# A change to a kernel

A Trainium2 kernel in raw Bass. Each change is traced through the code before it is run; then its result is given, and at the end why.

## The inputs

From the reference program:

~~~python
kernel_name = 'mk_adj_preln_d2_adj_256_64c5e9'
_drawn_inputs = setup_inputs
def setup_inputs(seed: int = 0):
    np.random.seed(seed)
    _w = jnp.asarray
    def _rec_inputs():
        import jax
        import jax.numpy as jnp
        _gk = jax.random.key(seed)
        x = -0.0002928 + 1 * jax.random.normal(jax.random.fold_in(_gk, 1), (8, 2048, 256), jnp.float32)
        _w = (1.0 + jnp.arange(2048, dtype=jnp.float32)) ** -0.5
        _w = _w / _w.mean()
        _pij = jnp.clip(0.00195312 * _w[:, None] * _w[None, :], 0.0, 1.0)
        _a = jax.random.uniform(jax.random.fold_in(_gk, 2), (8, 2048, 2048)) < _pij
        adj = _a.astype(jnp.int32)
        return x, adj
    x, adj = _rec_inputs()
    def _L0_gnn_setup():
        import jax, jax.numpy as jnp
        import numpy as np
        NEG_INF = -1000000000.0
        LEAKY_SLOPE = 0.2
        key = jax.random.key(seed)
        k1, k2, k3, k4, k5 = jax.random.split(key, 5)
        B, N, F_in, F_out = (8, 2048, 256, 256)
        x = jax.random.normal(k1, (B, N, F_in), dtype=jnp.float32)
        adj = jax.random.randint(k2, (B, N, N), 0, 2, dtype=jnp.int32)
        W = jax.random.normal(k3, (F_out, F_in), dtype=jnp.float32) * 0.05
        a_src = jax.random.normal(k4, (F_out,), dtype=jnp.float32) * 0.05
        a_dst = jax.random.normal(k5, (F_out,), dtype=jnp.float32) * 0.05
        return {'x': x, 'adj': adj, 'W': W, 'a_src': a_src, 'a_dst': a_dst}
    _L0_gnn_all = _L0_gnn_setup()
    _L0_gnn_in = {k: v for k, v in _L0_gnn_all.items() if k in ('W', 'a_src', 'a_dst', )}
    del _L0_gnn_all
    def _L1_gnn_setup():
        import jax, jax.numpy as jnp
        import numpy as np
        NEG_INF = -9000000000000000.0
        ALPHA = 0.2
        key = jax.random.key(seed)
        k1, k2, k3, k4 = jax.random.split(key, 4)
        B, N, C_IN, C_OUT, H = (8, 2048, 256, 256, 4)
        node_feats = jax.random.normal(k1, (B, N, C_IN), dtype=jnp.float32)
        adj_matrix = jax.random.randint(k2, (B, N, N), 0, 2, dtype=jnp.int32)
        eye = jnp.eye(N, dtype=jnp.int32)[None]
        adj_matrix = jnp.maximum(adj_matrix, eye)
        W = jax.random.normal(k3, (C_OUT, C_IN), dtype=jnp.float32) * (1.414 / np.sqrt(C_IN))
        b = jnp.zeros((C_OUT,), dtype=jnp.float32)
        a = jax.random.normal(k4, (H, 2 * (C_OUT // H)), dtype=jnp.float32) * 0.1
        return {'node_feats': node_feats, 'adj_matrix': adj_matrix, 'W': W, 'b': b, 'a': a}
    _L1_gnn_all = _L1_gnn_setup()
    _L1_gnn_in = {k: v for k, v in _L1_gnn_all.items() if k in ('W', 'b', 'a', )}
    del _L1_gnn_all
    return {
        "x": x,
        "adj": adj,
        "L0_gnn_W": _L0_gnn_in["W"],
        "L0_gnn_a_src": _L0_gnn_in["a_src"],
        "L0_gnn_a_dst": _L0_gnn_in["a_dst"],
        "L1_gnn_W": _L1_gnn_in["W"],
        "L1_gnn_b": _L1_gnn_in["b"],
        "L1_gnn_a": _L1_gnn_in["a"],
    }
def setup_inputs(seed=0):
    import zlib
    import numpy as np
    out = dict(_drawn_inputs(seed))
    spreads = {'L1_gnn_b': (0.0, 0.1)}
    factors = {}
    for name, (base, spread) in spreads.items():
        noise = np.random.default_rng([zlib.crc32(name.encode()), seed]).standard_normal(out[name].shape)
        drawn = base * np.exp(spread * noise) if base else spread * noise
        out[name] = jnp.asarray(drawn.astype(out[name].dtype))
    for name, factor in factors.items():
        out[name] = (out[name] * factor).astype(out[name].dtype)
    return out
~~~

## The kernel

This version passes the check below. Parts that the changes do not touch are left out, as marked.

~~~python
import concourse.bass as bass
from concourse import mybir
from contextlib import ExitStack
def gat_two_layers(nc: bass.Bass, x_in: bass.AP, adj: bass.AP, W0: bass.AP, a0_src: bass.AP, a0_dst: bass.AP,
                   W1: bass.AP, b1: bass.AP, a1: bass.AP, out: bass.AP):
    fp32, bf16, fp16 = mybir.dt.float32, mybir.dt.bfloat16, mybir.dt.float16
    u8, i8, u32, fp8 = mybir.dt.uint8, mybir.dt.int8, mybir.dt.uint32, mybir.dt.float8e4
    ALU, ACT, AX = mybir.AluOpType, mybir.ActivationFunctionType, mybir.AxisListType
    B, N, F = x_in.shape
    P = 128
    KC = F // P
    NJ = N // P
    CH = 4
    NC = NJ // CH
    CI = CH * P
    H = a1.shape[0]
    C = F // H
# ... lines 18 to 23 left out
    JG = 4
    G = NJ // JG
    HG = H * G
    BRING = 4
    CRING = 2
    CG = HG - G
    LEAD = 3
    CF = C + 1
    NS, NN = 3 * CF, 2 * CF
    ROWS = 2
    MARK = 64.0
    LOW = 2.0 ** 11
    LEAKY = 0.2
    EPS = 1e-5
    TINY = 1.2e-38
    CHUNKS = B * NC
    XSLOTS = 2 * NC
    MSLOTS = NC + 2
    def order(do_a, do_b, do_m, do_l):
        events = []
        for h in range(H):
            last = h == H - 1
            a = [("A", G * h + i) for i in range(G)] if do_a else [None] * G
            g = [("G", h, i) for i in range(G)] if do_b else [None] * G
            m = [("M", h, i) for i in range(2)] if do_m else [None] * 2
            load = [("L", 1 + (h + ROWS) // CH, (h + ROWS) % CH)] if (do_m if h + ROWS < CH else do_l) else []
# ... lines 50 to 63 stand in the diff
            if e[0] == "A":
                if nxt and nxt[0] == "G":
                    out_order += [("C0", nxt[2])] if nxt[1] == 0 else []
# ... lines 67 to 75 stand in the diff
    NR = CRING
    ctx = ExitStack()
    with ctx:
        def sb(name, shape, dt=fp32):
            return ctx.enter_context(nc.sbuf_tensor(name, shape, dt))
# ... lines 81 to 87 left out
        AT_NUMA = AT_C + CRING * JG * CI
        AT_NUMS = AT_NUMA + CH * (F + 1) * 4
# ... lines 90 to 97 left out
        numA = part(AT_NUMA, CH * (F + 1) * 4, fp32).rearrange("p (k e) -> p k e", k=CH)
        numS = part(AT_NUMS, CH * NS * 4, fp32).rearrange("p (k e) -> p k e", k=CH)
        numN = part(AT_NUMN, CH * NN * 4, fp32).rearrange("p (k e) -> p k e", k=CH)
        S1 = part(0, NJ * E1 * 4, fp32).rearrange("p (j e) -> p j e", j=NJ)
# ... lines 102 to 104 left out
        split = part(AT_NUMS, CH * H * CF * 4, fp32).rearrange("p (j e) -> p j e", e=CF)
# ... lines 106 to 108 left out
        xb = sb("xb", [P, XSLOTS, CH, F])
        S0 = sb("S0", [P, NJ, E0])
        Sw = sb("Sw", [P, NJ, H, 3, CF], bf16)
        Sv = sb("Sv", [P, NJ, H, 2, CF], fp16)
# ... lines 113 to 117 left out
        bias = sb("bias", [P, E1])
        ident = sb("ident", [P, P])
        identb = sb("identb", [P, P], bf16)
# ... lines 121 to 136 stand in the diff
        scale = sb("scale", [P, H])
        scale_inv = sb("scale_inv", [P, H])
        d_part = [sb("d_part0", [P, 1]), sb("d_part1", [P, H])]
# ... lines 140 to 148 left out
        alone = sb("alone", [P, NC, CH])
        denA = sb("denA", [P, CH])
        denB = sb("denB", [P, CH])
        accA = pb("accA", [P, CH, 512])
        accB = pb("accB", [P, 3, 512])
        misc_ps = pb("misc_ps", [P, 512])
# ... lines 155 to 166 stand in the diff
        def heads_view(L, col):
            if L == 0:
                return S0[:, :, F + col:F + col + 1]
            return S1.rearrange("p j (h e) -> p j h e", h=H)[:, :, :, C + col]
        def layer_index(ph, L):
            return 2 * ph if L == 0 else 2 * ph - 1
        def misc_before(kind, ph):
            first = 3 + NC
# ... lines 175 to 194 left out
        def wait(eng, s, value):
            if not isinstance(value, int) or value > 0:
                eng.wait_ge(s, value)
        def wait_alone(eng, s, value):
            wait(eng, s, value)
            eng.sem_inc(S["passed"], 1)
# ... lines 201 to 203 left out
                steps("A", STEP_A, 0, c)
# ... lines 205 to 207 left out
                    steps("AB", STEP_AB, ph, c)
            features("AB", B - 1)
            with eng.Fori(0, NC - 2) as c:
                steps("AB", STEP_AB, B - 1, c)
            steps("AB", STEP_AB_NEXT_LAST, B - 1, NC - 2)
            steps("AB", STEP_AB_LAST, B - 1, NC - 1)
            features("B", B)
            with eng.Fori(0, NC) as c:
                steps("B", STEP_B, B, c)
# ... lines 217 to 253 left out
        def _(pool):
            adj_view = adj.rearrange("b (q r p) n -> (b q) r p n", r=CH, p=P)
            def load_adj(q, r):
# ... lines 257 to 262 stand in the diff
                load_adj(0, r)
            pool.memset(half[:, :], 0.5)
            pool.memset(minus_half[:, :], -0.5)
            pool.memset(minus_one[:, :], -1.0)
# ... lines 267 to 274 left out
            last.then_inc(S["consts"], 1)
            pool.wait_ge(S["bound"], 1)
            pool.tensor_tensor(w_norm[:, :], w_norm[:, :], half[:, 0:KC], ALU.pow).then_inc(S["bound"], 1)
            pool.wait_ge(S["bound"], 4)
            pool.tensor_tensor(scale[:, :], scale_inv[:, :], minus_one[:, 0:H], ALU.pow).then_inc(S["bound"], 1)
            for r in range(ROWS, CH):
# ... lines 281 to 365 stand in the diff
                        xs = xb[:, (n + NC) % XSLOTS, :, h * C:(h + 1) * C]
                        ns, nn = numS[:, :, 0:CF], numN[:, :, 0:CF]
# ... lines 368 to 373 stand in the diff
                        done(0)
                        pool.tensor_tensor(nn, nn, low, ALU.add)
                        pool.tensor_tensor(ns, ns, numS[:, :, 2 * CF:3 * CF], ALU.add).then_inc(S["b_sum"], 1)
# ... lines 377 to 381 left out
                        pool.tensor_tensor(ns, ns, nn, ALU.add).then_inc(S["b_sum"], 1)
                        done(3)
                        pool.tensor_scalar(denB[:, :], ns[:, :, C], TINY, None, ALU.max).then_inc(S["b_sum"], 1)
# ... lines 385 to 392 left out
                        pool.tensor_tensor(xs, xs, ns[:, :, 0:C], ALU.add).then_inc(S["x2_ready"], 1)
# ... lines 394 to 397 left out
        def _(act):
            act.sem_inc(S["a_moved"], 1)
            act.sem_inc(S["b_moved"], 1)
# ... lines 401 to 427 left out
            def move_rb(misc, unit):
                act.wait_ge(S["misc_done"], misc + 1)
                nc.scalar.activation(Rb[:, unit, :], misc_ps[:, :], ACT.Copy).then_inc(S["misc_used"], 1)
            for r in range(CH):
                for half_ in range(2):
                    move_mask(0, r, half_)
# ... lines 434 to 444 stand in the diff
                    act.wait_ge(S["yt_turned"], f + 1)
                    wait(act, S["feat_done"], CH * (f - 1))
                    for k in range(KC):
                        nc.scalar.activation(yT[:, s, k, :], accA[:, k, :], ACT.Copy,
                                             accum_out=ysum[:, L, k, t:t + 1]).then_inc(S["yt_ready"], 1)
                def move_features(t):
                    for k in range(CH):
                        g = CH * (NC * layer_index(ph, 0) + t) + k
                        act.wait_ge(S["feat_done"], g + 1)
                        nc.scalar.activation(S0[:, CH * t + k, :], accA[:, 2 + k % 2, 0:E0], ACT.Copy)\
                            .then_inc(S["feat_moved"], 1)
                def exps(L):
                    i = layer_index(ph, L)
                    act.wait_ge(S["chain"], 4 * i + 4)
                    nc.scalar.activation(v[L][:, :, :], dd[L][:, :, :], ACT.Exp, scale=LEAKY)\
                        .then_inc(S["exp_ready"], 1)
                    if L == 1:
                        nc.scalar.activation(wv[:, :, :], dd[1][:, :, :], ACT.Exp)
                    nc.scalar.activation(w[L][:, :, :], dd[L][:, :, :], ACT.Exp, scale=1 - LEAKY)
                    col = slice(H, H + 1) if L == 0 else slice(0, H)
                    nc.scalar.activation(R[:, :, col], ss[L][:, :, :], ACT.Exp, scale=-(1 - LEAKY))\
# ... lines 466 to 471 stand in the diff
                    norm(1, 0)
                    move_yt(1, 0)
                    wait(act, S["x1_ready"], NC * ph + 1)
                    norm(1, 1)
                    for t in range(1, NC):
# ... lines 477 to 479 left out
                        elif kind == "AB":
                            norm(0, 0)
                if kind == "A":
                    norm(0, 0)
                if kind == "B":
# ... lines 485 to 490 stand in the diff
                move_yt(0, 1)
                norm(0, 2)
# ... lines 493 to 496 left out
                norm(0, 3)
                move_features(1)
                if kind == "AB":
# ... lines 500 to 512 stand in the diff
                first_r = True
                def compare(i):
                    h, g, slot = i // G, i % G, i % CRING
                    if g == 0:
                        act.wait_ge(S["misc_used"], rb_for(kind, ph, c, h))
                    skipped = 0 if i - CRING >= G else G
                    act.wait_ge(S["n_ready"], HG * (n - NC) + (NR + i - CRING + 1 - skipped))
                    for jj in range(JG):
                        last = nc.scalar.activation(cmp[:, slot, jj, :], Rb[:, h, :], ACT.Sign,
                                                    bias=w[1][:, JG * g + jj, h:h + 1], scale=-1.0)
                    last.then_inc(S["c_ready"], 1)
                for e in events:
# ... lines 525 to 533 left out
                            act.wait_ge(S["tile_ready"], NJ * n + NJ)
# ... lines 535 to 540 left out
                    elif e[0] == "G":
                        i = G * e[1] + e[2] + LEAD
                        if G <= i < HG:
                            compare(i)
# ... lines 545 to 552 stand in the diff
                        h = e[1]
                        act.wait_ge(S["bits_free"], HG * (n - NC) + (BRING + G * h + G))
                        act.wait_ge(S["x2_ready"], H * (n - NC) + (h + 1))
# ... lines 556 to 562 left out
        def _(pe):
# ... lines 564 to 608 left out
            def features(kind, ph):
                def turn_y(L, t):
                    f, s = NC * layer_index(ph, L) + t, t % 2
                    wait(pe, S["yt_ready"], 2 * f)
                    for k in range(CH):
                        pe.wait_ge(S["y_ready"], CH * f + (k + 1))
# ... lines 615 to 617 left out
                    last.then_inc(S["yt_turned"], 1)
                def feats(L, t):
                    f, s = NC * layer_index(ph, L) + t, t % 2
                    pe.wait_ge(S["yt_ready"], 2 * f + 2)
                    for k in range(CH):
                        g = CH * f + k
                        wait(pe, S["feat_moved"], g - 1)
                        for kc in range(KC):
                            last = nc.tensor.matmul(accA[:, 2 + k % 2, 0:COLS[L]], yT[:, s, kc, k * P:(k + 1) * P],
                                                    WT[L][:, kc, :], start=kc == 0, stop=kc == KC - 1)
                        last.then_inc(S["feat_done"], 1)
                def turn_max(L):
                    i, m = layer_index(ph, L), misc_before_layer(kind, ph, L)
                    pe.wait_ge(S["chain"], 4 * i + 1)
                    wait(pe, S["misc_used"], m)
                    wait(pe, S["mask_ready"], turned_before(kind, ph))
# ... lines 634 to 637 left out
                def mean(L):
# ... lines 639 to 673 left out
                if kind == "AB":
                    first_r(1, (2, 3))
                feats(0, 3)
# ... lines 677 to 683 stand in the diff
                turned = 2 * CH * CHUNKS if kind == "B" else 2 * CH * n + 2 * CH
                first_r = True
                for e in events:
                    if e[0] == "A":
# ... lines 688 to 693 stand in the diff
                                                    S0[:, j, 0:F + 1], start=j == 0, stop=j == NJ - 1)
# ... lines 695 to 704 stand in the diff
                            j = JG * g + jj
                            for k in range(CH):
# ... lines 707 to 729 left out
        def _(dve):
            dve.sem_inc(S["tile_free"], RING)
            dve.sem_inc(S["bits_free"], BRING)
            dve.sem_inc(S["n_ready"], NR)
            dve.wait_ge(S["w_loaded"], 16 * (6 + 2 * H))
            nc.vector.tensor_tensor(squares, Wn[:, 1, :, :], Wn[:, 1, :, :], ALU.mult).then_inc(S["setup"], 1)
# ... lines 736 to 738 left out
            nc.vector.tensor_reduce(w_norm[:, :], squares, AX.X, ALU.add).then_inc(S["bound"], 1)
            dve.wait_ge(S["bound"], 2)
            nc.vector.scalar_tensor_tensor(out=f_bound[:, :], in0=w_norm[:, :], scalar=float(F) ** 0.5,
                                           in1=b_abs[:, :], op0=ALU.mult, op1=ALU.add).then_inc(S["bound"], 1)
            dve.wait_ge(S["prep_t"], 4 * KC + 2)
            nc.vector.tensor_reduce(scale_inv[:, :], accA[:, 3, 0:F].rearrange("p (h c) -> p h c", h=H),
                                    AX.X, ALU.max).then_inc(S["setup"], 1)
# ... lines 746 to 768 stand in the diff
                        dve.wait_ge(S["feat_done"], g + 1)
                        nc.vector.tensor_tensor(S1[:, CH * t + k, :], accA[:, 2 + k % 2, 0:E1], bias[:, :], ALU.add)\
                            .then_inc(S["feat_moved"], 1)
                def maxima(L):
                    first = NC * layer_index(ph, L)
                    dve.wait_ge(S["feat_moved"], CH * (first + NC))
                    nc.vector.tensor_reduce(d_part[L][:, :], heads_view(L, 0).rearrange("p j h -> p h j"),
                                            AX.X, ALU.max).then_inc(S["chain"], 1)
                    dve.wait_ge(S["yt_ready"], 2 * (first + NC))
                    if L == 0 and kind == "AB":
                        dve.wait_ge(S["misc_done"], misc_before_layer(kind, ph, 1) + 2)
                    nc.vector.tensor_reduce(ysums[:, :], ysum[:, L, :, :], AX.X, ALU.add).then_inc(S["chain"], 1)
                def shifted(L):
# ... lines 782 to 788 left out
                    nc.vector.tensor_tensor(ss[L][:, :, :], heads_view(L, 1), dmax_b, ALU.add).then_inc(S["chain"], 1)
# ... lines 790 to 793 left out
                    if L == 0:
                        nc.vector.tensor_scalar(mean_h[0][:, :], misc_ps[:, 0:E0], 1.0 / N, None, ALU.mult)\
                            .then_inc(S["misc_used"], 1)
                    else:
                        nc.vector.memset(heads_view(1, 0), 1.0)
                        nc.vector.scalar_tensor_tensor(out=mean_h[1][:, :], in0=misc_ps[:, 0:E1], scalar=1.0 / N,
                                                       in1=bias[:, :], op0=ALU.mult, op1=ALU.add)\
# ... lines 801 to 807 stand in the diff
                        nc.vector.tensor_copy(S0[:, js, F:F + 1], v[0][:, js, :]).then_inc(S["hv_ready"], 1)
                def split_features(t):
                    js = slice(CH * t, CH * t + CH)
                    i = NC * (ph - 1) + t
                    raw = S1[:, js, :].rearrange("p j (h e) -> p (j h) e", h=H)[:, :, 0:CF]
                    parts = Sw[:, js, :, :, :].rearrange("p j h a e -> p (j h) a e")
                    if t == 0:
                        dve.wait_ge(S["misc_used"], misc_before_layer(kind, ph, 1) + 2)
                        dve.wait_ge(S["exp_ready"], 4 * ph)
                        dve.wait_ge(S["x2_ready"], H * NC * (ph - 1) + 1)
                    else:
                        dve.wait_ge(S["sw_ready"], i)
                    ws = wv[:, js, :].rearrange("p j h -> p (j h)").unsqueeze(2)
                    nc.vector.tensor_tensor(split, raw, ws.to_broadcast([P, CH * H, CF]), ALU.mult)\
                        .then_inc(S["s_made"], 1)
                    dve.wait_ge(S["s_made"], i + 1)
                    nc.vector.tensor_copy(parts[:, :, 0, :], split).then_inc(S["s_chain"], 1)
                    dve.wait_ge(S["s_chain"], 3 * i + 1)
                    nc.vector.tensor_tensor(split, split, parts[:, :, 0, :], ALU.subtract).then_inc(S["s_chain"], 1)
                    dve.wait_ge(S["s_chain"], 3 * i + 2)
                    nc.vector.tensor_copy(parts[:, :, 1, :], split).then_inc(S["s_chain"], 1)
# ... lines 829 to 863 stand in the diff
                for e in vector_order(events):
                    if e[0] == "A":
                        j = e[1]
                        if j == 0:
                            dve.wait_ge(S["misc_used"], rb_for(kind, ph, c, H if kind != "A" else 0))
                            dve.wait_ge(S["mask_ready"], 2 * CH * n + 2 * CH)
                        if j % 2 == 0:
                            dve.wait_ge(S["tile_free"], NJ * n + (j + 2))
# ... lines 872 to 877 stand in the diff
                            first_compare = False
                            dve.wait_ge(S["misc_used"], rb_for(kind, ph, c, 0))
                            dve.wait_ge(S["sv_ready"], NC * ph)
# ... lines 881 to 886 left out
                    slot = g % BRING
# ... lines 888 to 918 left out
~~~

## The check

Each version is built for the chip and then run in the instruction-level simulator with its race detector on. The run must end, and the outputs must be finite and agree with the reference within bounds. A version can fail by a data race, a semaphore race, a deadlock, NaN or inf, wrong values, a read of memory that it has not written, or a refusal by the build. The simulator fills memory that was never written with NaN and refuses most reads of bytes that still belong to an earlier tile. The race detector takes semaphore waits and drains, with what follows from them, as order. Queue order serves between TensorE's matmuls and transposes, except in the row-tile case below; on another engine it does not order a compute instruction's write after an earlier compute instruction's read, whatever the distance. It also counts as data races, when nothing orders them, two engines on one PSUM bank and 32-partition quadrant, reads included; two matmuls from different row tiles of one tiling mode into one bank and quadrant; and two Pool instructions in which different Q7 cores both read or both write the same 16 partitions, the cores being counted from each operand's start partition. A wait on an engine's compute instruction covers its earlier compute instructions. Most reads of SBUF or PSUM bytes last written under another tensor's name are refused, padding included.

## Change 1, to the kernel above

~~~diff
--- before.py
+++ after.py
@@ -50,14 +50,15 @@
             r = [("R", h)] if do_b else []
             ra = [("R", H)] if do_a and last else []
             ea = [("EA",)] if do_a and last else []
+            x1 = [("X1",)] if do_a and last else []
             eb = [("EB", h)] if do_b else []
             if not last:
                 events += [a[0], a[1], g[0], m[0], g[1], a[2], m[1]] + load + [g[2], a[3]] + r + [g[3]] + eb
             else:
-                events += [a[0], a[1], m[0], g[0], a[2], m[1]] + load + [g[1], a[3]] + ea + r + [g[2]] + ra + [g[3]] + eb
+                events += [a[0], a[1], m[0], g[0], a[2], m[1]] + load + [g[1], a[3]] + ea + r + [g[2]] + ra + [g[3]] + x1 + eb
         return [e for e in events if e]
     def vector_order(events):
-        work = [e for e in events if e[0] in "AG"]
+        work = [e for e in events if e[0] in ("A", "G", "X1")]
         out_order = []
         for i, e in enumerate(work):
             nxt = work[i + 1] if i + 1 < len(work) else None
@@ -67,9 +68,13 @@
                     out_order += [("N", nxt[1], nxt[2]), e, ("S", nxt[1], nxt[2])]
                 else:
                     out_order += [e]
+            elif e[0] == "X1":
+                out_order += [e]
             elif ("N", e[1], e[2]) not in out_order:
                 out_order += [("C0", e[2])] if e[1] == 0 else []
                 out_order += [("N", e[1], e[2]), ("S", e[1], e[2])]
+            if e[0] == "G" and e[1:] == (0, 0):
+                out_order += [("MEAN",)]
         return out_order
     STEP_A, STEP_AB, STEP_B = order(1, 0, 1, 1), order(1, 1, 1, 1), order(0, 1, 0, 0)
     STEP_AB_NEXT_LAST, STEP_AB_LAST = order(1, 1, 1, 0), order(1, 1, 0, 0)
@@ -121,16 +126,16 @@
         mean_h = [sb("mean_h0", [P, E0]), sb("mean_h1", [P, E1])]
         ysum = sb("ysum", [P, 2, KC, NC])
         ysums = sb("ysums", [P, KC])
-        stats = sb("stats", [P, 2, CH, 6])
-        mv = sb("mv", [P, 2, CH, 2])
-        var_eps = sb("var_eps", [P, 2, CH])
-        neg_mean = sb("neg_mean", [P, 2, CH])
+        stats = sb("stats", [P, 3, CH, 6])
+        mv = sb("mv", [P, 3, CH, 2])
+        var_eps = sb("var_eps", [P, 3, CH])
+        neg_mean = sb("neg_mean", [P, 3, CH])
         half = sb("half", [P, CH])
         minus_half = sb("minus_half", [P, CH])
         minus_one = sb("minus_one", [P, CH])
         alone_now = sb("alone_now", [P, CH])
-        rstd = sb("rstd", [P, 2, CH])
-        shift = sb("shift", [P, 2, CH])
+        rstd = sb("rstd", [P, 2, NC, CH])
+        shift = sb("shift", [P, 2, NC, CH])
         w_norm = sb("w_norm", [P, KC])
         b_abs = sb("b_abs", [P, KC])
         f_bound = sb("f_bound", [P, KC])
@@ -155,12 +160,13 @@
         turn_ps = misc_ps[:, :].bitcast(bf16).rearrange("p (j i) -> p j i", j=8)
         S_AT = ((0, 0), (0, NS), (1, 0), (2, 0))
         N_AT = ((1, NS), (1, NS + NN), (2, NS), (2, NS + NN))
-        names = """w_loaded consts prep_t prep_e bound x_loaded0 x_loaded1 x_loaded2 x_loaded3 adj0 adj1
-            stats_done mv_ready ve_ready rstd_ready norm_ready y_ready yt_turned yt_ready feat_done feat_moved
-            chain exp_ready scaled hv_ready s_made s_chain n_chain sw_ready sv_ready misc_done misc_used
-            tile_ready tile_free c_ready c0_ready n_ready bits_ready bits_free mask_turned mask_ready
-            a_moved a_den a_quot a_mean x1_ready mean_made mean_added b_moved b_sum b_den x2_ready
-            out_done r_now passed setup""".split()
+        names = """w_loaded consts prep_t prep_e bound setup x_loaded0 x_loaded1 x_loaded2 x_loaded3 adj0 adj1
+            stats_done0 stats_done1 mv_ready0 mv_ready1 ve_ready0 ve_ready1 rstd_ready0 rstd_ready1
+            norm_ready0 norm_ready1 y_ready yt_turned yt_ready feat_done feat_moved
+            chain exp_ready scaled hv_ready hv_late s_made s_chain n_made n_high n_rest sw_ready sv_ready
+            misc_done misc_used tile_ready tile_free c_ready c0_ready n_ready bits_ready bits_free
+            mask_turned mask_ready a_moved a_den a_rec a_sum x1_ready mean_added b_moved b_sum b_den x2_ready
+            out_done r_now passed""".split()
         S = {n: sem(n) for n in names}
         x_loaded = [S[f"x_loaded{t}"] for t in range(NC)]
         adj_loaded = [S[f"adj{r}"] for r in range(ROWS)]
@@ -257,6 +263,7 @@
                 wait(pool, S["mask_turned"], 2 * CH * q + 2 * (r - ROWS + 1))
                 pool.dma_start(adj_rows[:, r % ROWS, :], adj_view[q, r, :, :]).then_inc(adj_loaded[r % ROWS], 16)
             pool.sem_inc(S["x1_ready"], 1)
+            pool.sem_inc(S["norm_ready1"], 1)
             pool.sem_inc(S["x2_ready"], 1)
             pool.memset(a_cols[:, :, :], 0.0).then_inc(S["consts"], 1)
             for r in range(ROWS):
@@ -281,85 +288,57 @@
                 load_adj(0, r)
             for r in range(ROWS):
                 load_adj(1, r)
+            def norm(L, n, slot, place):
+                mv_ready, ve_ready = S[f"mv_ready{L}"], S[f"ve_ready{L}"]
+                rstd_ready, norm_ready = S[f"rstd_ready{L}"], S[f"norm_ready{L}"]
+                if L == 0:
+                    wait_alone(pool, norm_ready, n - 1)
+                wait_alone(pool, mv_ready, n + 1)
+                pool.tensor_scalar(var_eps[:, slot, :], mv[:, slot, :, 1], EPS, None, ALU.add)
+                pool.tensor_scalar(neg_mean[:, slot, :], mv[:, slot, :, 0], -1.0, None, ALU.mult)\
+                    .then_inc(ve_ready, 1)
+                pool.wait_ge(ve_ready, n + 1)
+                pool.tensor_tensor(rstd[:, L, place, :], var_eps[:, slot, :], minus_half[:, :], ALU.pow)\
+                    .then_inc(rstd_ready, 1)
+                pool.wait_ge(rstd_ready, n + 1)
+                pool.tensor_tensor(shift[:, L, place, :], rstd[:, L, place, :], neg_mean[:, slot, :], ALU.mult)\
+                    .then_inc(norm_ready, 1)
             def features(kind, ph):
-                for L in {"A": (0,), "AB": (1, 0), "B": (1,)}[kind]:
-                    first = NC * layer_index(ph, L)
+                if kind == "A":
                     for t in range(NC):
-                        f, s = first + t, t % 2
-                        pool.wait_ge(S["mv_ready"], f + 1)
-                        wait_alone(pool, S["y_ready"], CH * (f - 1))
-                        pool.tensor_scalar(var_eps[:, s, :], mv[:, s, :, 1], EPS, None, ALU.add)
-                        pool.tensor_scalar(neg_mean[:, s, :], mv[:, s, :, 0], -1.0, None, ALU.mult)\
-                            .then_inc(S["ve_ready"], 1)
-                        pool.wait_ge(S["ve_ready"], f + 1)
-                        pool.tensor_tensor(rstd[:, s, :], var_eps[:, s, :], minus_half[:, :], ALU.pow)\
-                            .then_inc(S["rstd_ready"], 1)
-                        pool.wait_ge(S["rstd_ready"], f + 1)
-                        pool.tensor_tensor(shift[:, s, :], rstd[:, s, :], neg_mean[:, s, :], ALU.mult)\
-                            .then_inc(S["norm_ready"], 1)
-                if kind == "A":
+                        norm(0, t, t % 2, t)
                     return
+                if kind == "AB":
+                    for t in range(NC - 1):
+                        norm(0, NC * ph + t, t % 2, t)
                 wait_alone(pool, S["exp_ready"], 4 * ph)
                 pool.tensor_tensor(v[1][:, :, :], v[1][:, :, :],
                                    scale[:, :].unsqueeze(1).to_broadcast([P, NJ, H]), ALU.mult)
                 pool.tensor_tensor(Rs[:, :, :], R[:, :, 0:H],
                                    scale_inv[:, :].unsqueeze(1).to_broadcast([P, NJ, H]), ALU.mult)\
                     .then_inc(S["scaled"], 1)
+                if kind == "AB":
+                    norm(0, NC * ph + (NC - 1), (NC - 1) % 2, NC - 1)
                 wait_alone(pool, S["scaled"], ph)
+                def raw_of(t):
+                    return S1[:, CH * t:CH * t + CH, :].rearrange("p j (h e) -> p (j h) e", h=H)[:, :, 0:CF]
+                def rest(t):
+                    high = Sv[:, CH * t:CH * t + CH, :, 0, :].rearrange("p j h e -> p (j h) e")
+                    wait_alone(pool, S["n_high"], NC * (ph - 1) + (t + 1))
+                    pool.tensor_tensor(raw_of(t), raw_of(t), high, ALU.subtract).then_inc(S["n_rest"], 1)
                 for t in range(NC):
-                    js = slice(CH * t, CH * t + CH)
-                    i = NC * (ph - 1) + t
-                    raw = S1[:, js, :].rearrange("p j (h e) -> p (j h) e", h=H)[:, :, 0:CF]
-                    parts = Sv[:, js, :, :, :].rearrange("p j h a e -> p (j h) a e")
-                    wait_alone(pool, S["s_made"], i + 1)
-                    vs = v[1][:, js, :].rearrange("p j h -> p (j h)").unsqueeze(2)
-                    pool.tensor_tensor(raw, raw, vs.to_broadcast([P, CH * H, CF]), ALU.mult)\
-                        .then_inc(S["n_chain"], 1)
-                    wait_alone(pool, S["n_chain"], 3 * i + 1)
-                    pool.tensor_copy(parts[:, :, 0, :], raw).then_inc(S["n_chain"], 1)
-                    wait_alone(pool, S["n_chain"], 3 * i + 2)
-                    pool.tensor_tensor(raw, raw, parts[:, :, 0, :], ALU.subtract).then_inc(S["n_chain"], 1)
-                    wait_alone(pool, S["n_chain"], 3 * i + 3)
-                    pool.tensor_scalar(parts[:, :, 1, :], raw, LOW, None, ALU.mult).then_inc(S["sv_ready"], 1)
+                    wait_alone(pool, S["s_made"], NC * (ph - 1) + (t + 1))
+                    vs = v[1][:, CH * t:CH * t + CH, :].rearrange("p j h -> p (j h)").unsqueeze(2)
+                    pool.tensor_tensor(raw_of(t), raw_of(t), vs.to_broadcast([P, CH * H, CF]), ALU.mult)\
+                        .then_inc(S["n_made"], 1)
+                    if t:
+                        rest(t - 1)
+                rest(NC - 1)
             def steps(kind, events, ph, c):
                 n = ph * NC + c
-                if kind != "A":
-                    x1 = xb[:, (n + NC) % XSLOTS, :, :].rearrange("p k (h c) -> p k h c", h=H)
-                    prod = numA[:, :, 0:F].rearrange("p k (h c) -> p k h c", h=H)
-                    mean = mean_h[1][:, :].rearrange("p (h e) -> p h e", h=H)[:, :, 0:C]
-                    wait_alone(pool, S["sw_ready"], NC * ph)
-                    for k in range(CH):
-                        last = pool.tensor_tensor(prod[:, k, :, :], mean,
-                                                  alone[:, c, k:k + 1].unsqueeze(2).to_broadcast([P, H, C]), ALU.mult)
-                    last.then_inc(S["mean_made"], 1)
-                    wait_alone(pool, S["mean_made"], n - (NC - 1))
-                    for k in range(CH):
-                        last = pool.tensor_tensor(x1[:, k, :, :], x1[:, k, :, :], prod[:, k, :, :], ALU.add)
-                    last.then_inc(S["mean_added"], 1)
-                    wait_alone(pool, S["mean_added"], n - (NC - 1))
                 for e in events:
-                    if e[0] == "EA":
-                        xs = xb[:, n % XSLOTS, :, :]
-                        wait_alone(pool, S["a_moved"], n + 2)
-                        pool.tensor_scalar(alone_now[:, :], numA[:, :, F], 0.0, None, ALU.is_equal)
-                        pool.tensor_scalar(denA[:, :], numA[:, :, F], TINY, None, ALU.max).then_inc(S["a_den"], 1)
-                        wait_alone(pool, S["a_den"], 2 * n + 1)
-                        pool.tensor_copy(alone[:, c, :], alone_now[:, :])
-                        pool.tensor_tensor(denA[:, :], denA[:, :], minus_one[:, :], ALU.pow)\
-                            .then_inc(S["a_den"], 1)
-                        pool.wait_ge(S["a_den"], 2 * n + 2)
-                        pool.tensor_tensor(numA[:, :, 0:F], numA[:, :, 0:F],
-                                           denA[:, :].unsqueeze(2).to_broadcast([P, CH, F]), ALU.mult)\
-                            .then_inc(S["a_quot"], 1)
-                        pool.wait_ge(S["a_quot"], n + 1)
-                        pool.tensor_tensor(xs, xs, numA[:, :, 0:F], ALU.add).then_inc(S["a_mean"], 1)
-                        wait_alone(pool, S["a_mean"], 2 * n + 1)
-                        for k in range(CH):
-                            last = pool.tensor_tensor(numA[:, k, 0:F], mean_h[0][:, 0:F],
-                                                      alone_now[:, k:k + 1].to_broadcast([P, F]), ALU.mult)
-                        last.then_inc(S["a_mean"], 1)
-                        wait_alone(pool, S["a_mean"], 2 * n + 2)
-                        pool.tensor_tensor(xs, xs, numA[:, :, 0:F], ALU.add).then_inc(S["x1_ready"], 1)
+                    if e[0] == "X1":
+                        norm(1, n, 2, c)
                     elif e[0] == "EB":
                         h = e[1]
                         g = H * (n - NC) + h
@@ -368,6 +347,8 @@
                         def done(i):
                             wait_alone(pool, S["b_sum"], 6 * g + (i + 1))
                         wait_alone(pool, S["b_moved"], g + 2)
+                        if h == 0:
+                            wait_alone(pool, S["mean_added"], n - (NC - 1))
                         low = numN[:, :, CF:2 * CF]
                         pool.tensor_scalar(low, low, 1 / LOW, None, ALU.mult)
                         pool.tensor_tensor(ns, ns, numS[:, :, CF:2 * CF], ALU.add).then_inc(S["b_sum"], 1)
@@ -434,11 +415,11 @@
             def features(kind, ph):
                 def norm(L, t):
                     f, s = NC * layer_index(ph, L) + t, t % 2
-                    act.wait_ge(S["norm_ready"], f + 1)
+                    act.wait_ge(S[f"norm_ready{L}"], NC * (ph - L) + (t + 1 + L))
                     wait(act, S["yt_turned"], f - 1)
                     for k in range(CH):
                         nc.scalar.activation(y[:, s, k, :], xb[:, (NC * (ph - L) + t) % XSLOTS, k, :], ACT.Relu,
-                                             bias=shift[:, s, k:k + 1], scale=rstd[:, s, k:k + 1])\
+                                             bias=shift[:, L, t, k:k + 1], scale=rstd[:, L, t, k:k + 1])\
                             .then_inc(S["y_ready"], 1)
                 def move_yt(L, t):
                     f, s = NC * layer_index(ph, L) + t, t % 2
@@ -466,6 +447,16 @@
                         .then_inc(S["exp_ready"], 1)
                     act.wait_ge(S["exp_ready"], 2 * i + 2)
                     nc.scalar.activation(R_now[:, :, col], R[:, 0:CH, col], ACT.Copy).then_inc(S["r_now"], 1)
+                def high(t):
+                    act.wait_ge(S["n_made"], NC * (ph - 1) + (t + 1))
+                    nc.scalar.activation(Sv[:, CH * t:CH * t + CH, :, 0, :].rearrange("p j h e -> p (j h) e"),
+                                         S1[:, CH * t:CH * t + CH, :].rearrange("p j (h e) -> p (j h) e", h=H)[:, :, 0:CF],
+                                         ACT.Copy).then_inc(S["n_high"], 1)
+                def low(t):
+                    act.wait_ge(S["n_rest"], NC * (ph - 1) + (t + 1))
+                    nc.scalar.activation(Sv[:, CH * t:CH * t + CH, :, 1, :].rearrange("p j h e -> p (j h) e"),
+                                         S1[:, CH * t:CH * t + CH, :].rearrange("p j (h e) -> p (j h) e", h=H)[:, :, 0:CF],
+                                         ACT.Copy, scale=LOW).then_inc(S["sv_ready"], 1)
                 m1, m0 = misc_before_layer(kind, ph, 1) + 2, misc_before_layer(kind, ph, 0) + 2
                 if kind != "A":
                     wait(act, S["n_ready"], NR + HG * (NC * ph - NC))
@@ -485,6 +476,11 @@
                     exps(1)
                     for unit in range(H):
                         move_rb(m1 + unit, unit)
+                    high(0)
+                    for t in range(1, NC):
+                        high(t)
+                        low(t - 1)
+                    low(NC - 1)
                     return
                 move_yt(0, 0)
                 norm(0, 1)
@@ -500,13 +496,29 @@
                     move_rb(m1, 0)
                     move_rb(m1 + 1, 1)
                 move_yt(0, 3)
+                if kind == "AB":
+                    high(0)
                 move_features(2)
                 if kind == "AB":
                     move_rb(m1 + 2, 2)
                     move_rb(m1 + 3, 3)
+                    high(1)
                 move_features(3)
+                if kind == "AB":
+                    low(0)
                 exps(0)
                 move_rb(m0, H)
+                for t in range(NC // 2, NC):
+                    for j in range(CH * t, CH * t + CH):
+                        nc.scalar.activation(S0[:, j, 0:F], S0[:, j, 0:F], ACT.Copy, scale=v[0][:, j, :])
+                    js = slice(CH * t, CH * t + CH)
+                    nc.scalar.activation(S0[:, js, F:F + 1], v[0][:, js, :], ACT.Copy).then_inc(S["hv_late"], 1)
+                if kind == "AB":
+                    high(2)
+                    low(1)
+                    high(3)
+                    low(2)
+                    low(3)
             def steps(kind, events, ph, c):
                 n = ph * NC + c
                 misc = misc_before_step(kind, ph, c)
@@ -545,8 +557,6 @@
                     elif e[0] == "EA":
                         act.wait_ge(S["tile_free"], NJ * n + (RING + NJ))
                         act.wait_ge(S["x1_ready"], n + 1)
-                        if kind != "A":
-                            act.wait_ge(S["mean_added"], n - (NC - 1))
                         nc.scalar.activation(numA[:, :, :], accA[:, :, 0:F + 1], ACT.Copy)\
                             .then_inc(S["a_moved"], 1)
                     elif e[0] == "EB":
@@ -677,7 +687,6 @@
                 turn_max(0)
                 mean(0)
                 first_r(0, (H,))
-                wait_alone(pe, S["hv_ready"], NC * ph + NC)
             def steps(kind, events, ph, c):
                 n = ph * NC + c
                 misc = misc_before_step(kind, ph, c)
@@ -688,6 +697,11 @@
                         j = e[1]
                         if j == 0:
                             pe.wait_ge(S["a_moved"], n + 1)
+                        if j % CH == 0:
+                            t = j // CH
+                            early = t < NC // 2
+                            wait_alone(pe, S["hv_ready" if early else "hv_late"],
+                                       NC // 2 * ph + (t + 1 - (0 if early else NC // 2)))
                         pe.wait_ge(S["tile_ready"], NJ * n + (j + 1))
                         for k in range(CH):
                             last = nc.tensor.matmul(accA[:, k, 0:F + 1], tiles[:, j % RING, k * P:(k + 1) * P],
@@ -695,10 +709,10 @@
                         last.then_inc(S["tile_free"], 1)
                     elif e[0] == "G":
                         h, g = e[1:]
+                        if h == 0:
+                            wait_alone(pe, S["sw_ready"], NC * (ph - 1) + (g + 1))
+                            wait_alone(pe, S["sv_ready"], NC * (ph - 1) + (g + 1))
                         if g == 0:
-                            if h == 0:
-                                pe.wait_ge(S["sw_ready"], NC * ph)
-                                pe.wait_ge(S["sv_ready"], NC * ph)
                             pe.wait_ge(S["b_moved"], H * (n - NC) + (h + 1))
                         wait_alone(pe, S["bits_ready"], HG * (n - NC) + (G * h + g + 1))
                         for jj in range(JG):
@@ -746,23 +760,19 @@
             dve.wait_ge(S["setup"], 3)
             nc.vector.tensor_scalar(scale_inv[:, :], scale_inv[:, :], 1.0, 2.0 ** -14, ALU.max, ALU.mult)\
                 .then_inc(S["bound"], 1)
+            def mean_variance(L, n, slot, used):
+                wait_alone(dve, S[f"norm_ready{L}"], used)
+                for k in range(CH):
+                    last = nc.vector.bn_stats(stats[:, slot, k, :], xb[:, n % XSLOTS, k, :])
+                last.then_inc(S[f"stats_done{L}"], 1)
+                wait_alone(dve, S[f"stats_done{L}"], n + 1)
+                for k in range(CH):
+                    last = nc.vector.bn_aggr(mv[:, slot, k, :], stats[:, slot, k, :])
+                last.then_inc(S[f"mv_ready{L}"], 1)
             def features(kind, ph):
-                def statistics(L, t):
-                    f, s = NC * layer_index(ph, L) + t, t % 2
-                    b = ph - L
-                    xs = xb[:, (NC * b + t) % XSLOTS, :, :]
-                    if L == 0:
-                        dve.wait_ge(x_loaded[t], 16 * b + 16)
-                    else:
-                        dve.wait_ge(S["x1_ready"], NC * b + (t + 2))
-                    wait_alone(dve, S["norm_ready"], f - 1)
-                    for k in range(CH):
-                        last = nc.vector.bn_stats(stats[:, s, k, :], xs[:, k, :])
-                    last.then_inc(S["stats_done"], 1)
-                    wait_alone(dve, S["stats_done"], f + 1)
-                    for k in range(CH):
-                        last = nc.vector.bn_aggr(mv[:, s, k, :], stats[:, s, k, :])
-                    last.then_inc(S["mv_ready"], 1)
+                def statistics0(t):
+                    dve.wait_ge(x_loaded[t], 16 * ph + 16)
+                    mean_variance(0, NC * ph + t, t % 2, NC * ph + t - 1)
                 def move_features(t):
                     for k in range(CH):
                         g = CH * (NC * layer_index(ph, 1) + t) + k
@@ -801,7 +811,7 @@
                             .then_inc(S["misc_used"], 1)
                 def scale_features():
                     dve.wait_ge(S["exp_ready"], 4 * ph + 1)
-                    for t in range(NC):
+                    for t in range(NC // 2):
                         for j in range(CH * t, CH * t + CH):
                             nc.vector.tensor_scalar(S0[:, j, 0:F], S0[:, j, 0:F], v[0][:, j, :], None, ALU.mult)
                         js = slice(CH * t, CH * t + CH)
@@ -829,35 +839,35 @@
                     dve.wait_ge(S["s_chain"], 3 * i + 3)
                     nc.vector.tensor_tensor(parts[:, :, 2, :], split, parts[:, :, 1, :], ALU.subtract)\
                         .then_inc(S["sw_ready"], 1)
-                if kind != "A":
+                both = kind == "AB"
+                if kind == "A":
                     for t in range(NC):
-                        statistics(1, t)
+                        statistics0(t)
+                else:
+                    if both:
+                        statistics0(0)
+                        statistics0(1)
                     move_features(0)
-                    if kind == "AB":
-                        statistics(0, 0)
                     move_features(1)
-                    if kind == "AB":
-                        statistics(0, 1)
+                    if both:
+                        statistics0(2)
                     move_features(2)
                     move_features(3)
                     maxima(1)
-                    if kind == "AB":
-                        statistics(0, 2)
                     shifted(1)
-                    if kind == "AB":
-                        statistics(0, 3)
-                    for t in range(NC if kind == "B" else 2):
-                        split_features(t)
-                else:
-                    for t in range(NC):
-                        statistics(0, t)
+                    split_features(0)
+                    if both:
+                        statistics0(3)
+                    split_features(1)
+                    split_features(2)
+                    if not both:
+                        split_features(3)
                 if kind != "B":
                     maxima(0)
                     shifted(0)
                     scale_features()
-                if kind == "AB":
-                    for t in range(2, NC):
-                        split_features(t)
+                if both:
+                    split_features(3)
             def steps(kind, events, ph, c):
                 n = ph * NC + c
                 first_compare = True
@@ -872,6 +882,40 @@
                         nc.vector.scalar_tensor_tensor(out=tiles[:, j % RING, :], in0=Rb[:, H, :],
                                                        scalar=w[0][:, j, :], in1=mask[:, n % MSLOTS, j, :],
                                                        op0=ALU.max, op1=ALU.mult).then_inc(S["tile_ready"], 1)
+                        continue
+                    if e[0] == "MEAN":
+                        for k in range(CH):
+                            xk = xb[:, (n + NC) % XSLOTS, k, :].rearrange("p (h c) -> p h c", h=H)
+                            last = nc.vector.scalar_tensor_tensor(
+                                out=xk, in0=mean_h[1][:, :].rearrange("p (h e) -> p h e", h=H)[:, :, 0:C],
+                                scalar=alone[:, c, k:k + 1], in1=xk, op0=ALU.mult, op1=ALU.add)
+                        last.then_inc(S["mean_added"], 1)
+                        continue
+                    if e[0] == "X1":
+                        if kind != "A":
+                            dve.wait_ge(S["mean_added"], n - (NC - 1))
+                        dve.wait_ge(S["a_moved"], n + 2)
+                        nc.vector.tensor_scalar(alone_now[:, :], numA[:, :, F], 0.0, None, ALU.is_equal)
+                        nc.vector.tensor_scalar(alone[:, c, :], numA[:, :, F], 0.0, None, ALU.is_equal)
+                        nc.vector.tensor_scalar(denA[:, :], numA[:, :, F], TINY, None, ALU.max)\
+                            .then_inc(S["a_den"], 1)
+                        dve.wait_ge(S["a_den"], n + 1)
+                        nc.vector.reciprocal(denA[:, :], denA[:, :]).then_inc(S["a_rec"], 1)
+                        xs = xb[:, n % XSLOTS, :, :]
+                        for k in range(CH):
+                            last = nc.vector.scalar_tensor_tensor(
+                                out=xs[:, k, :], in0=mean_h[0][:, 0:F], scalar=alone_now[:, k:k + 1],
+                                in1=xs[:, k, :], op0=ALU.mult, op1=ALU.add)
+                        last.then_inc(S["a_sum"], 1)
+                        dve.wait_ge(S["a_rec"], n + 1)
+                        dve.wait_ge(S["a_sum"], n + 1)
+                        for k in range(CH):
+                            last = nc.vector.scalar_tensor_tensor(
+                                out=xs[:, k, :], in0=numA[:, k, 0:F], scalar=denA[:, k:k + 1],
+                                in1=xs[:, k, :], op0=ALU.mult, op1=ALU.add)
+                        last.then_inc(S["x1_ready"], 1)
+                        dve.wait_ge(S["x1_ready"], n + 2)
+                        mean_variance(1, n, 2, n + 1)
                         continue
                     if e[0] == "C0":
                         if first_compare:
~~~

### Trace

1. Hunks in order.
- `order`: adds event X1 after `g[3]` of the last head; `vector_order` keeps X1 and inserts MEAN after G(0,0).
- Buffers: `stats`, `mv`, `var_eps`, `neg_mean` get 3 slots; `rstd`, `shift` become [P,2,NC,CH].
- Semaphores: per-layer `stats_done`, `mv_ready`, `ve_ready`, `rstd_ready`, `norm_ready`; new `hv_late`, `n_made`, `n_high`, `n_rest`, `a_rec`, `a_sum`; `mean_made`, `a_quot`, `a_mean`, `n_chain` go.
- Pool: `norm_ready1` seeded 1; new `norm`; copies to Sv leave; EA and mean work leave; EB at h=0 waits `mean_added`.
- Act: norm index; `high`, `low`; late half of the S0 scaling; EA loses its `mean_added` wait.
- PE: waits on `hv_ready`, `hv_late`, `sw_ready`, `sv_ready` per group.
- Vector: `mean_variance`, `scale_features` halved, `split_features` reordered, MEAN and X1.

2. Constants: N=2048, NJ=16, CH=4, NC=4, H=4, C=64, G=4, HG=16, XSLOTS=8. For layer 1, step n writes x1 into slot n%8; the next phase's step n+4 reads (n+4+4)%8 = n%8. Growth: rstd and shift go from 8 to 32 fp32 each, +192 bytes together, plus stats 96, mv 32, var_eps 16, neg_mean 16: 352 bytes. The total cannot be formed from the print.

3. Semaphore count. The Trainium skill's overview gives 256 per core. The new list has 63 names, so it fits.

4. Does `e[0] in "AG"` to a tuple matter? Formerly "EA" was not a substring of "AG"; "A" and "G" were. Equal. X1's place: last head events for AB end `ra, g[3], x1, eb`. In `vector_order` an A looks at `nxt`; the last A, a[3], is followed by g[2], then g[3], then X1. For g[2], already emitted with a[3]; the `elif` test is skipped. For g[3], not emitted, so N and S follow. X1 is before the `elif` that indexes e[1], so `("X1",)` never reaches it. MEAN comes after the G(0,0) event.

5. Position of MEAN for AB: head 0 events are a0,a1,g0,m0,g1,a2,m1,load,g2,a3,r,g3,eb. Vector work: A0, A1, G00, G01, A2, G02, A3, G03. A1's nxt is G00, so N(0,0),A1,S(0,0) with C0 first; then G00 emits MEAN. For kind B, G00 emits C0,N,S and MEAN. For kind A no G exists. MEAN falls through before the C0 branch with `continue`. Good.

6. MEAN operands: out and in1 are xk, [P,4,64]; in0 is mean_h[1] [P,4,64], E1 = H*(C+1) by `"p (h e)"`, sliced to C; scalar alone [P,1]. All SBUF, Vector, fp32. The scalar and inputs start at partition 0, so no quadrant issue. What orders mean_h[1]? It was written by Vector's `misc_used` in the features; `split_features(0)` waits `misc_used` >= misc_before+2 on dve, the mean's increment presumably being among those. Order closed there.

7. What orders MEAN's read of `alone[:, c]` against its writer? Vector's X1 of the previous phase wrote it; X1 then waits `a_den` n+1, whose increment is on a later instruction of Vector, and "A wait on an engine's compute instruction covers its earlier compute instructions". Closed. In phase ph, X1 of step c overwrites alone[:, c] after MEAN of step c: X1 waits `mean_added` n-(NC-1), which at n=4 is 1. MEAN at n=4 increments to 1. Closed, for kind != "A".

8. MEAN writes xb slot (n+4)%8, that is x1. Earlier readers: Act's norm(1,t) and bn_stats. Act's norm(1,t) reads that slot; the resulting y_ready leads to yT, feats, feat_moved and the dve waits on `feat_moved` in `maxima(1)` for all four t. That chain orders the reads before MEAN. bn_stats readers are on Vector itself: X1's `mean_variance` waits `stats_done1`. Closed. Then Pool's EB reads xs after `mean_added` n-3 at h=0; heads 1 to 3 follow in Pool order, one wait covering them. EB at h writes columns h*64.. of xs. The x slot load for later phases waits on out_done in a part not shown.

9. X1 against its inputs. `a_moved` is seeded with 1 by Act, incremented once per EA: after step n it is n+2. `dve.wait_ge(S["a_moved"], n + 2)` is right. Who next overwrites numA? Within a phase, Act's EA of n+1, guarded by `x1_ready` >= n+2... The line says `act.wait_ge(S["x1_ready"], n + 1)` for step n; seeded 1 by Pool, so step n+1 waits n+2, produced by step n's last add. Good: numA readers finish. The split alias: `split` starts at AT_NUMS, beyond numA (AT_NUMS = AT_NUMA + CH*(F+1)*4). S1 starts at byte 0 of the same arena, NJ*E1*4 = 16*260*4 = 16640 bytes; cmp ring AT_C and others may alias S1. S1 is last read by `low(3)` on Act and by `rest(3)` on Pool. This was formerly read last by Pool's final copy with `sv_ready`.

10. Who first writes the S1 arena in steps? Vector's bits/C0 work. Vector's tiles (A events) may sit in the arena. Formerly, Vector waited `dve.wait_ge(S["sv_ready"], NC * ph)` before its first compare only; tiles at j=0 waited `misc_used` rb_for and mask_ready. For tile j=0 in AB, C0 is not before A0 (A0 emitted, then N,A1,S). If tiles lived in that arena the passing code would already have raced with Pool's copies unless `misc_used` covered it; the lines for tiles are left out. Vector's bits and C0 writes come after its `sv_ready` wait NC*ph. `low` increments `sv_ready`, so that wait covers the read. EA writes numA on Act: it waits x1_ready and tile_free 16n+RING+16, which comes from PE matmuls after tile_ready. PE waits `sv_ready` NC*(ph-1)+(g+1) at G(0,g); G(0,3) gives NC*ph, and it precedes A(12..) in head 3, so `tile_free` covers it.

11. numS, numN and split: written by Vector's split (fp32) and read last by `parts[:, :, 2]` subtract, `sw_ready`. EB's moves on Act wait on PE results after `sw_ready`. Closed.

12. Old PE waits `sw_ready >= NC*ph` at g=0; now per g. PE reads Sw/Sv tiles of js group g: JG=4=CH so group g equals t=g. Good. Later heads have waited all four at head 0. Is `wait_alone` legal with counts? ph=1: 0+(g+1). Good; kind "B", ph=8: 4*7+(g+1)=29..32, total produced 32. Right.

13. Deadlock question: PE at A0 needs `hv_ready`, NC//2*ph+(t+1): ph 0 t=0 → 1, t=1 → 2, late t=2: 0+(3-2)=1, t=3: 2. Produced: Vector 2 per phase, Act 2 per phase. Matches. Kind "AB" after low(3)?  Act's hv_late precede `high(2)`. high(2) waits n_made 3 for ph 1, Pool needs `s_made` 3 from split_features(2) by Vector before maxima(0). high(3) needs split_features(3)'s `s_made`, after scale_features, which waits `exp_ready` 4*ph+1 — Act's exps(0), before. Good. Earlier on Act: `high(0)` sits after move_yt(0,3), which needs statistics0(3), issued after split_features(0) by Vector; split_features(0) waits `misc_used` m+2 (Vector and PE) and `exp_ready` 4*ph from exps(1), before. Pool: norm(0,3) comes after `scaled`, before n_made; Vector statistics0(3) waits `norm_ready0` NC*ph+2, produced in the first loop. Good. `high(1)` needs split_features(1), after statistics0(3), no Act dependency. split(1) waits `sw_ready` i only. `low(0)` needs rest(0): Pool order n_made(0), n_made(1), rest(0); rest(0) waits n_high 1. n_made(1) needs s_made 2. Good. low(1) needs rest(1), after n_made(2): produced. low(2) needs n_made(3): split(3), good. `move_features(2)` waits feat_done; Pool's n_made does not feed it.

14. Circular check on statistics0(0), (1) early, before `move_features(0)`: x_loaded[t] >= 16*ph+16 for phase ph is a DMA into slot (4ph+t)%8, which needs output of batch ph-2 stored; kind AB phase ph comes after all EBs of phase ph-1. No dependence on this phase's Vector. Pool: three norm(0) loops precede `scaled`; statistics0(2) follows move_features(1), which waits on feat_done from norm(1,*) on Act; norm(1) needs norm_ready1, from the previous steps' X1. Act's norm(0,0) happens in the t loop after layer-1 parts. Closed.

15. Pool slot reuse: norm(0) slot t%2 for var_eps: `wait_alone(norm_ready, n-1)` covers n-2's shift read. Slot 2 (L=1): norm(1,n) writes var_eps slot 2 after `mv_ready1` n+1, and mean_variance(1,n) waited `norm_ready1` n+1, seed 1, so n norms finished: transitively ordered. Vector mv slot 0 rewrite waits norm_ready0 >= n-1: shift n-2 done; mv was read by neg_mean, before. stats likewise by `stats_done`: bn_stats(n) writing over stats read by bn_aggr(n-2), whose mv_ready the norm waited on. Closed. `wait_alone(..., -1)` skips at n=0: `wait` omits value <= 0.

16. rstd[L=0, t] rewrite in the next phase while Act's norm read it: Pool's norm(0, NC*ph+t) waits mv_ready0, set after Vector's statistics0, set in ph after previous steps; Act's reads of ph-1 led to feat_moved, chain, and Vector's `maxima(0)` waits. Closed. rstd[1,c]: Pool's X1 norm(1,n) writes place c; Act's reads in features of the same phase precede feat_moved, which Vector waits before X1's mv_ready. Act's norm(1,t) wait: NC*(ph-1)+t+2; seed 1 gives n+2 with n = 4(ph-1)+t. Right, and covers x1 writes on Vector through mv_ready1.

17. X1 in Vector order: denA written by Vector, read by its second loop; the rewrite at n+1 needs order after those reads: `dve.wait_ge(S["x1_ready"], n + 2)` follows. alone_now read covered by the `a_sum` wait. xs first loop in1: the norm(0) reader of slot n%8 on Act is ordered by `maxima(0)`'s feat_moved. denA reciprocal waits a_den. The second loop waits a_rec, a_sum. The write-after-read of `denA` in place is one instruction. Values: x + mean*alone + num/den; with alone, num=0, den=TINY: 1/1.2e-38 = 8.3e37, finite, times 0 is 0. mean_h[0] was made on Vector with `misc_used` and no visible wait by X1; j==0's wait on misc_used rb_for lies after it. Good.

18. Does X1 deadlock with EA? Vector's X1 needs a_moved n+2 (Act's EA), which needs the tiles' matmuls, all issued before. Act's EA is before R and the events g[2], g[3]; Vector's N for g2, g3 precede X1. Compare ahead by LEAD=3 has been emitted earlier. MEAN waits nothing. EB for h=3 is after X1 on Pool: norm(1,n) waits mv_ready1, needing Vector's X1, which needs mean_added from Vector itself. EB 3 produces x2_ready, which Act's next EB waits; no loop.

19. Act's late scaling: `activation(S0[:, j, 0:F], ..., Copy, scale=v[0][:, j, :])`, v[0] is [P,NJ,1], scale pointer [P,1]. It reads v[0], written by Act's own exps(0). The wait on `exp_ready` 2i+2 inside `exps` covers v, and `chain` 4i+4 covers S0 and the readers of column F. The increment of `hv_late` is on the last copy, so one PE wait covers the four scalings. Copy with a pointer scale is a form the ScalarE page describes.

20. Act's `high`/`low` write Sv fp16 in SBUF, scale 2048 immediate, matching the old LOW product. Sv's earlier PE readers are ordered through `x2_ready`, `s_made`, `n_made`. Pool's `rest` writes raw only after `n_high`, Act's `low` reads after `n_rest`. Column C is included because raw is CF wide. Closed.

21. Semaphore origin: `x1_ready` is seeded by Pool and incremented by Vector. Act's first wait for 1 can only be met by the seed, because Vector's first increment needs `a_moved` 2, which comes after that wait. Hence no mixed meeting. `norm_ready1` is Pool's alone; `sv_ready` is Act's alone.

22. Weighing: no fault was found on the printed lines. The riskiest new access is Act's read of S1 in `low(3)` against later arena writes; it closes at `dve.wait_ge(S["sv_ready"], NC * ph)` and the PE waits per group. What remains open is the arena's left-out layout and the register-held offset of `alone[:, c, k:k + 1]` as a scalar. The forecast is a pass.

Verdict before the run: it passes the check (chance of passing: 73 in 100).

### Result

The version failed with a semaphore race.

~~~text
SemaphoreRace: Activation (I-2209) increments semaphore 126:feat_moved from 32 to 33 and is not ordered after DVE (I-9242)'s wait for it >= 32, which can be met by DVE (I-9236) (incremented it to 32) and also by this update: on hardware the wait may pass after either.
~~~

## Trying a fix

In the first AB phase, layer 1 raises `feat_moved` from 16 to 32 on DVE. `maxima(1)` then waits for CH*(4+4) = 32 (I-9242), met by I-9236. Activation's layer-0 `move_features(0)` makes 33 (I-2209). Its `feat_done` 33 rests on PE's wait for g-1 = 31, so neither DVE's 32nd increment nor its wait precedes it. Formerly `statistics(0, 2)` stood behind `maxima(1)`, and `norm(0, 2)` on Activation passed that order on, likely ahead of `move_features(0)`, whose call is left out. Moving `statistics0(2)` before `move_features(2)` removed it. Activation must therefore come after the 32 increments. A wait there also protects PE's own wait for 32 at g = 33; restoring the late statistics would undo the reordering. The opposite hand-over is covered by `maxima(0)`.

~~~diff
--- before.py
+++ after.py
@@ -432,4 +432,6 @@
                     for k in range(CH):
                         g = CH * (NC * layer_index(ph, 0) + t) + k
+                        if t == 0 and k == 0:
+                            wait(act, S["feat_moved"], g)
                         act.wait_ge(S["feat_done"], g + 1)
                         nc.scalar.activation(S0[:, CH * t + k, :], accA[:, 2 + k % 2, 0:E0], ACT.Copy)\
~~~

At phase 1 the added wait is for g = 32, so Activation's 33rd increment follows every increment counted by DVE's wait and by PE's. In phase 0 g is 0 and the wait is omitted. DVE's last layer-1 move needs `feat_done` 32 and `statistics0(2)`, neither of which needs Activation's layer-0 moves, so no deadlock is expected. No memory is added. The main risk is a second fault in the large change, hidden until now. Chance of passing: 77 in 100.

The patched version passed the check.

The pass bears out the cause; the patched version was not run on a chip. The wait cures the fault: Activation's first layer 0 move of a phase follows Vector's last of layer 1, and the early statistics stay. What it gives up is any overlap of those two moves, which use different banks of `accA`. The `move_features(0)` call's place was a guess at left-out lines, marked likely; the patch does not rest on it.

## Why change 1 failed

The deciding rule is this: an update that can also meet a wait which did not count it is a race unless it is ordered after that wait or after the increments which the wait counted. Before the change it followed the wait, if the left-out call of `move_features(0)` stands after `norm(0, 2)`.

A chip could be harmed (not run): `maxima(1)` could read the last block of `S1` before it lands. The Trainium skill's VectorE page says that the DRAIN does not make a same-engine read after write safe, and reports stale reads with no semaphore between two consecutive Vector instructions.

The trace in hindsight. Step 21, "Semaphore origin", went wrong by omission. It checked `x1_ready`, `norm_ready1` and `sv_ready`, and never `feat_moved`, although both engines' `move_features` print `.then_inc(S["feat_moved"], 1)`. Steps 13 to 15 examined the moved statistics for deadlock and slot reuse; which order the old place of `statistics(0, 2)` had supplied was not asked.

Step 8 relied on the very wait that fails: "the dve waits on `feat_moved` in `maxima(1)` for all four t". A total of 32 does not prove that all four blocks of layer 1 were moved. The test was to set PE's `wait(pe, S["feat_moved"], g - 1)` at g = 32 beside that total.

Steps 6 and 9 also took `E1` as H*(C+1) = 260. `heads_view(1, 1)` reads column C + 1 of each head, so a head has at least C + 2 columns and `E1` is at least 264; the failure does not turn on this.

To carry over. When a change moves work earlier on an engine, list every semaphore that two engines increment and check that the other engine's next increment still follows each wait that does not count it, or the increments which that wait counts; the moved work may have carried that order.
